# A change to a kernel

A Trainium2 kernel in raw Bass. Each change is traced through the code before it is run; then its result is given, and at the end why.

## The inputs

From the reference program:

~~~python
kernel_name = 'mk_conv_attn_hybrid_d2_conv_nchw512_r4_dbc99f'
~~~

The reference program's inputs, by name, type and shape:

~~~text
x: float32 [16, 128, 28, 28]
L0_conv_dw_w: float32 [128, 1, 3, 3]
L0_conv_dw_b: float32 [128]
L0_conv_bn1_g: float32 [128]
L0_conv_bn1_b: float32 [128]
L0_conv_bn1_m: float32 [128]
L0_conv_bn1_v: float32 [128]
L0_conv_pw_w: float32 [128, 128, 1, 1]
L0_conv_pw_b: float32 [128]
L0_conv_bn2_g: float32 [128]
L0_conv_bn2_b: float32 [128]
L0_conv_bn2_m: float32 [128]
L0_conv_bn2_v: float32 [128]
L1_attn_Wq: float32 [128, 128]
L1_attn_Wk: float32 [128, 128]
L1_attn_Wv: float32 [128, 128]
L1_ffn_Wr: float32 [128, 8]
L1_ffn_W1: float32 [8, 128, 512]
L1_ffn_b1: float32 [8, 512]
L1_ffn_W2: float32 [8, 512, 128]
L1_ffn_b2: float32 [8, 128]
~~~

## The kernel

This version passes the check below. Parts that the changes do not touch are left out, as marked.

~~~python
from contextlib import ExitStack
import concourse.bass as bass
from concourse import mybir
F32 = mybir.dt.float32
F16 = mybir.dt.float16
BF16 = mybir.dt.bfloat16
I32 = mybir.dt.int32
U32 = mybir.dt.uint32
ALU = mybir.AluOpType
ACT = mybir.ActivationFunctionType
AX = mybir.AxisListType
P = 128
IMAGES, SIDE = 16, 28
L = SIDE * SIDE
HALF = L // 2
TOKENS = IMAGES * L
TT, NT = 112, 7
PAD = SIDE + 2
TAPS = 9
EPS = 1e-5
GROUP = 4
DW_THRESH, PW_THRESH = 4.0, 0.001
Q_THRESH, K_THRESH, V_THRESH = 0.25, 0.25, 0.3
E, HID = 8, 512
FC = HID // P
WSCALE = 64.0
TILE = 256
REGION = TOKENS + TILE
TILES = (2 * TOKENS + E * (TILE - 1)) // TILE
LEAST_TILES = 2 * TOKENS // TILE
XROWS = E * REGION + (TILES - LEAST_TILES + 1) * TILE
ROW = 2 * P + 6
SKIP = 1.0e6
MAXT = TOKENS // TILE + 1
BANK = 512
DEEP = 4
LOOP_END = (TILES - 3) // DEEP
POOL_CONSTS = 25
W_LOADS = 18
CHANNEL_PARAMETERS = ("dw_b", "pw_b", "bn1_g", "bn1_b", "bn1_m", "bn1_v", "bn2_g", "bn2_b", "bn2_m", "bn2_v")
GN = 2 * NT
LOGITS = NT * P
NORMS = 2 * NT + 1
STEPS = IMAGES + 4
LOOP_FROM, LOOP_TO = 6, IMAGES - 2
SUM_PARTS = 7
DVE_STEPS = {"x": 4, "norm": 7, "z": 16}
def build(nc, a, out):
    xs = nc.dram_tensor("dispatched_rows", (XROWS, ROW // 2), U32, kind="Internal").ap()
    ys = nc.dram_tensor("expert_rows", (2 * TOKENS, P), F32, kind="Internal").ap()
    x_img = a["x"].rearrange("b c h w -> b c (h w)")
    out_img = out.rearrange("b c h w -> b c (h w)")
    with ExitStack() as ctx:
        def sb(name, shape, dt):
            return ctx.enter_context(nc.sbuf_tensor(name, shape, dt))
        def sem(name):
            return ctx.enter_context(nc.semaphore(name))
        psum = [ctx.enter_context(nc.psum_tensor(f"pair_{n}", [P, 2 * BANK], F32)) for n in "abcd"]
        pa, pb, pc, pd = psum
        ident = sb("ident", [P, P], F32)
        ident16 = sb("ident16", [P, P], F16)
        group_avg = sb("group_avg", [P, P], F32)
        before = sb("before", [P, P], BF16)
# ... lines 64 to 66 left out
        w_t = sb("w_t", [P, 4, P], F32)
        chan = sb("chan", [P, 10], F32)
        dw_w = sb("dw_w", [P, TAPS], F32)
        dw64 = sb("dw64", [P, TAPS], F32)
        tap_diag = sb("tap_diag", [P, 2, TAPS, P], F16)
        bn = sb("bn", [P, 2, 8], F32)
        wr = sb("wr", [P, E], F32)
        wr_c = sb("wr_c", [P, E], F32)
        avg_all = sb("avg_all", [P, P], F32)
        w1 = sb("w1", [P, 2, E * HID], F16)
# ... lines 77 to 84 left out
        xb_x1 = sb("xb_x1", [P, 4 * L], F32)
        xb = xb_x1[:, 0:2 * L].rearrange("p (u l) -> p u l", u=2)
        x1 = xb_x1[:, 2 * L:4 * L].rearrange("p (u l) -> p u l", u=2)
        xn64 = sb("xn64", [P, L], F32)
        padx = sb("padx", [P, 2, 2, PAD, PAD], F16)
        h1 = sb("h1", [P, L], F32)
        h2 = sb("h2", [P, L], F32)
        gs = sb("gs", [P, 32], F32)
        gst = sb("gst", [P, 12], F32)
        pw_masked = sb("pw_masked", [P, P], F32)
        st = sb("st", [TT, 2 * NT * 6], F32)
        ln = sb("ln", [TT, 5, 2 * NT], F32)
        var = sb("var", [P, NORMS], F32)
        root = sb("root", [P, NORMS], F32)
        newt = sb("newt", [P, 2, NORMS], F32)
        rstd = sb("rstd", [P, NORMS], F32)
        shift = sb("shift", [P, NORMS], F32)
# ... lines 102 to 106 left out
        sv = sb("sv", [TT, NT * P], BF16)
# ... lines 108 to 140 left out
        o = w2_place[:, 2 * NT * P:2 * NT * P + 2 * L].rearrange("p (u l) -> p u l", u=2)
        S = {n: sem(n) for n in (
            "w_loaded", "pool_const", "w_turned", "w_copied", "consts_ready", "bn_var", "bn_root",
            "dve_taps", "taps_ready", "dve_set", "b2_split", "b2_moved",
            "x_loaded_0", "x_loaded_1", "again_0", "again_1", "gstat_ready", "gmean_ready", "gvar_ready", "xn_ready", "xhi_ready", "xlo_ready", "conv_ready",
            "h1_ready", "pwm_ready", "pw_ready", "h2_ready", "x1_ready",
            "stats1_ready", "stats2_ready", "var_ready", "root_ready", "norm_ready",
            "t1_ready", "xn1_ready", "xnt_ready", "xt_ready",
            "q_ready", "k_ready", "v_ready", "sq_ready", "sk_ready", "sv_ready",
# ... lines 150 to 160 left out
        PAIRS = IMAGES // 2
        def some(value):
            return not (isinstance(value, int) and value <= 0)
        class Step:
            def __init__(self, k, j, u):
                self.k, self.j, self.u = k, j, u
            def image(self, d):
                if isinstance(self.k, int) and not 0 <= self.k - d < IMAGES:
                    return None
                return self.k - d, self.j + (self.u - d) // 2, (self.u - d) % 2
# ... lines 171 to 178 left out
        def tiles(eng, group):
            group(0, 0, DEEP)
            with eng.Fori(1, LOOP_END) as n:
                group(DEEP * n, n, DEEP)
            for t in range(DEEP * LOOP_END, TILES, DEEP):
                group(t, t // DEEP, min(DEEP, TILES - t))
        def table(engine, entries, t, count, most):
            if isinstance(t, int):
                count = min(count, TILES - t)
            return nc.values_load_multi_w_load_instructions(
                entries[0:1, bass.ds(t, count)], engines=[engine], min_val=0, max_val=most,
                skip_runtime_bounds_check_because="VectorE has bounded every entry of the tables")[1]
        def later(t, n, u, d):
            if isinstance(t, int) and t + d >= TILES:
                return None
            return t + d, n + (u + d) // DEEP, (u + d) % DEEP
# ... lines 195 to 215 left out
            def body(step):
                j = step.j
                if step.u == 0 and step.image(0):
                    if some(2 * j):
                        sp.wait_ge(S["w_lo_ready"], 2 * j)
                    sp.dma_start(w_stage[:, 0, :], a["L1_ffn_W1"][bass.ds(j, 1)].rearrange("a d h -> d (a h)")).then_inc(S["stage_loaded"], 16)
                    sp.dma_start(w_stage[:, 1, :].rearrange("p (f d) -> p f d", f=FC),
                                 a["L1_ffn_W2"][bass.ds(j, 1)].rearrange("a (f p) d -> p (a f) d", p=P)).then_inc(S["stage_loaded"], 16)
                if step.image(3):
                    i, _, u = step.image(3)
                    sp.wait_ge(S["t2_ready"], i + 1)
                    sp.dma_start(t2_all[:, bass.ds(i * L, L)], t2[:, u, :]).then_inc(S[f"t2_kept_{u}"], 16)
                    if not isinstance(i, int) or i + 2 < IMAGES:
                        sp.dma_start(x1[:, u, :], x_img[bass.ds(i + 2, 1)].rearrange("a c l -> c (a l)")).then_inc(S[f"again_{u}"], 16)
                if step.image(0) and (not isinstance(step.k, int) or step.k + 2 < IMAGES):
                    i, _, u = step.image(0)
                    sp.wait_ge(S["xn_ready"], i + 1)
                    sp.dma_start(xb[:, u, :], x_img[bass.ds(i + 2, 1)].rearrange("a c l -> c (a l)")).then_inc(S[f"x_loaded_{u}"], 16)
# ... lines 234 to 260 left out
            def load_y(i, j, u):
                if some(i - 1):
                    sp.wait_ge(S["ysum_ready"], i - 1)
                sp.dma_start(yl[:, u, :, :, :].rearrange("p t k d -> p t (k d)"),
                             y_img[bass.ds(i, 1)].rearrange("a p t d -> p (a t) d")).then_inc(S[f"yl_loaded_{u}"], 16)
# ... lines 266 to 271 left out
        def _(pool):
            G = nc.gpsimd
            done = [0]
            def const(ins):
                done[0] += 1
                ins.then_inc(S["pool_const"], 1)
            def settle():
                pool.wait_ge(S["pool_const"], done[0])
# ... lines 280 to 313 left out
            G.memset(pad_rows[:, :, 2 * P + 2:ROW].bitcast(F32), 0.0).then_inc(S["pad_ready"], 1)
            def gate(name, value):
                pool.wait_ge(S[name], value)
                pool.sem_inc(S["gates"], 1)
            rows_end = pool.to_reg(XROWS - 1)
            table_end = pool.to_reg(2 * TOKENS - 1)
            def body(step):
                if step.image(0):
                    i, _, u = step.image(0)
                    gate("xhi_ready", i + 1)
                    G.tensor_tensor(padx[:, 1, u, 1:1 + SIDE, 1:1 + SIDE], xn64[:, :].rearrange("p (h w) -> p h w", w=SIDE),
                                    padx[:, 0, u, 1:1 + SIDE, 1:1 + SIDE], ALU.subtract).then_inc(S["xlo_ready"], 1)
                if not step.image(4):
                    return
                i, j, u = step.image(4)
                pool.wait_ge(S["hi_ready"], i + 1)
                G.tensor_tensor(rows[:, u, :, P:2 * P], xf[:, :, :], rows[:, u, :, 0:P], ALU.subtract).then_inc(S["lo_ready"], 1)
                gate("lo_ready", i + 1)
                gate("rows_ready", i + 1)
                for t in range(NT):
                    for k in range(2):
                        pool.indirect_dma_start(
                            xs, bass.IndirectOffsetOnAxis(ap=pos[:, u, t, k:k + 1].bitcast(U32), axis=0),
                            rows[:, u, t, :].bitcast(U32), None, bounds_check=rows_end, oob_is_err=False).then_inc(S[f"sent_{u}"], 16)
            steps(pool, body)
            def store_tiles(t0, n, count):
                for u in range(count):
                    gate("y_copied", t0 + u + 1)
                    for s in range(2):
                        pool.indirect_dma_start(
                            ys, bass.IndirectOffsetOnAxis(ap=dest[:, u, s:s + 1].bitcast(U32), axis=0),
                            y[:, u, s, :], None, bounds_check=table_end, oob_is_err=False).then_inc(S[f"stored_{u}"], 16)
            tiles(pool, store_tiles)
        @block.tensor
        def _(pe):
            T = nc.tensor
# ... lines 350 to 353 left out
            last.then_inc(S["w_turned"], 1)
            T.transpose(pb[:, 0:E * FC], b1_raw[:, :], ident[0:E * FC, 0:E * FC]).then_inc(S["w_turned"], 1)
            T.matmul(pc[:, 0:E], avg_all[:], wr[:], start=True, stop=True).then_inc(S["w_turned"], 1)
            pe.wait_ge(S["w_copied"], 3)
            def group_mean(i):
                if some(i - 2):
                    pe.wait_ge(S["sk_ready"], i - 2)
                pe.wait_ge(S["gstat_ready"], i + 1)
                T.matmul(pc[:, 0:2], group_avg[:], gs[:, 8:10], start=True, stop=True).then_inc(S["gmean_ready"], 1)
            def conv(i, u, first, end):
                if first == 0:
                    if some(i):
                        pe.wait_ge(S["h2_ready"], i)
                    pe.wait_ge(S["taps_ready"], 1)
                    pe.wait_ge(S["xhi_ready"], i + 1)
                    pe.wait_ge(S["xlo_ready"], i + 1)
                for p in range(first, end):
                    tap, h = p // 2, p % 2
                    ky, kx = tap // 3, tap % 3
                    for m, (wp, xp) in enumerate(((0, 0), (0, 1), (1, 0))):
                        last = T.matmul(pa[:, h * BANK:h * BANK + HALF], tap_diag[:, wp, tap, :],
                                        padx[:, xp, u, ky + 14 * h:ky + 14 * h + 14, kx:kx + SIDE],
                                        start=(tap == 0 and m == 0), stop=(tap == TAPS - 1 and m == 2))
                if end == 2 * TAPS:
                    last.then_inc(S["conv_ready"], 1)
            def pointwise(i):
                pe.wait_ge(S["pwm_ready"], i + 1)
                pe.wait_ge(S["h1_ready"], i + 1)
                for h in range(2):
                    last = T.matmul(pa[:, h * BANK:h * BANK + HALF], pw_masked[:], h1[:, h * HALF:(h + 1) * HALF], start=True, stop=True)
                last.then_inc(S["pw_ready"], 1)
            def turn_x1(i, u):
                if some(NT * i - 1):
                    pe.wait_ge(S["seen_ready"], NT * i - 1)
                if some(i):
                    pe.wait_ge(S["xt_ready"], i)
                pe.wait_ge(S["x1_ready"], i + 1)
                for t in range(NT):
                    last = T.transpose(pb[0:TT, t * P:(t + 1) * P], x1[:, u, t * TT:(t + 1) * TT], ident[:])
                last.then_inc(S["t1_ready"], 1)
            def turn_xn(i):
                pe.wait_ge(S["xn1_ready"], i + 1)
                for t in range(NT):
                    last = T.transpose(pb[:, t * P:t * P + TT], xn[:, t, :], ident[0:TT, 0:TT])
                last.then_inc(S["xnt_ready"], 1)
            def project(i, w, ready):
                for c0, c1 in ((0, BANK), (BANK, L)):
                    last = T.matmul(pc[:, c0:c1], w_t[:, w, :], xt[:, c0:c1], start=True, stop=True)
                last.then_inc(S[ready], 1)
            def queries(step, i):
                if some(i):
                    pe.wait_ge(S["t2_ready"], i)
                if step.image(0):
                    pe.wait_ge(S["gvar_ready"], i + 3)
                pe.wait_ge(S["xt_ready"], i + 1)
                project(i, 0, "q_ready")
            def keys(i):
                pe.wait_ge(S["sq_ready"], i + 1)
                project(i, 1, "k_ready")
            def values(i):
                for t in range(NT):
                    last = T.matmul(pb[0:TT, t * P:(t + 1) * P], xt[:, t * TT:(t + 1) * TT], w_t[:, 2, :], start=True, stop=True)
                last.then_inc(S["v_ready"], 1)
# ... lines 417 to 466 left out
            def body(step):
                norm, cnv, add, att, moe = (step.image(d) for d in range(5))
                if norm:
                    group_mean(norm[0])
                if att:
                    scores(att[0], (0, 1, 2))
                if cnv:
                    conv(cnv[0], cnv[2], 0, 1)
                if att:
                    scores(att[0], (3,))
                if cnv:
                    conv(cnv[0], cnv[2], 1, 2)
                if att:
                    scores(att[0], (4,))
                if cnv:
                    conv(cnv[0], cnv[2], 2, 3)
                if att:
                    scores(att[0], (5, 6))
                if add:
                    turn_x1(add[0], add[2])
                if moe:
                    turn_t2(moe[0], moe[2])
                if cnv:
                    conv(cnv[0], cnv[2], 3, 6)
                if att:
                    attend(step, att[0])
                if cnv:
                    conv(cnv[0], cnv[2], 6, 14)
                if add:
                    turn_xn(add[0])
                if cnv:
                    conv(cnv[0], cnv[2], 14, 18)
                if add:
                    queries(step, add[0])
                    values(add[0])
                    keys(add[0])
                if cnv:
                    pointwise(cnv[0])
                if moe:
                    rank(moe[0])
            steps(pe, body)
            turned = pa[:].bitcast(F16)
            pe.wait_ge(S["tables_ready"], 1)
            pe.wait_ge(S["b2_moved"], 32)
            pe.wait_ge(S["w_lo_ready"], 2 * E)
            def turn(t, n, u):
# ... lines 513 to 574 left out
        def _(act):
            A = nc.scalar
# ... lines 577 to 579 left out
            act.wait_ge(S["pool_const"], POOL_CONSTS)
            act.wait_ge(S["bn_var"], 1)
            A.activation(bn[:, :, 1], bn[:, :, 0], ACT.Sqrt).then_inc(S["bn_root"], 1)
            def halves(pair):
                return pair[:, :].rearrange("p (h c) -> p h c", h=2)[:, :, 0:HALF]
            act.wait_ge(S["consts_ready"], 1)
            def group_norm(i, u):
                if some(i):
                    act.wait_ge(S["xlo_ready"], i)
                A.activation(xn64[:, :], xb[:, u, :], ACT.Identity, scale=gs[:, 22:23], bias=shift[:, GN:GN + 1]).then_inc(S["xn_ready"], 1)
                if some(i - 1):
                    act.wait_ge(S["conv_ready"], i - 1)
                act.wait_ge(S["xn_ready"], i + 1)
                A.activation(padx[:, 0, u, 1:1 + SIDE, 1:1 + SIDE], xn64[:, :].rearrange("p (h w) -> p h w", w=SIDE),
                             ACT.Identity).then_inc(S["xhi_ready"], 1)
            def first_relu(i):
                if some(i):
                    act.wait_ge(S["pw_ready"], i)
                act.wait_ge(S["conv_ready"], i + 1)
                A.activation(h1[:, :].rearrange("p (h c) -> p h c", h=2), halves(pa), ACT.Relu,
                             scale=bn[:, 0, 2:3], bias=bn[:, 0, 7:8]).then_inc(S["h1_ready"], 1)
            def second_relu(i):
                if some(i):
                    act.wait_ge(S["x1_ready"], i)
                act.wait_ge(S["pw_ready"], i + 1)
                A.activation(h2[:, :].rearrange("p (h c) -> p h c", h=2), halves(pa), ACT.Relu,
                             scale=bn[:, 1, 6:7], bias=bn[:, 1, 7:8]).then_inc(S["h2_ready"], 1)
            def layer_norm(out_, pair, n0, done):
                for t in range(NT):
                    last = A.activation(out_[:, t, :], pair[0:TT, t * P:(t + 1) * P], ACT.Identity,
                                        scale=rstd[0:TT, n0 + t:n0 + t + 1], bias=shift[0:TT, n0 + t:n0 + t + 1])
                last.then_inc(S[done], 1)
            def copy_xt(i):
                if some(i):
                    act.wait_ge(S["v_ready"], i)
                act.wait_ge(S["xnt_ready"], i + 1)
                A.activation(xt[:, :].rearrange("p (t k) -> p t k", k=TT), pb[:, 0:NT * P].rearrange("p (t k) -> p t k", k=P)[:, :, 0:TT],
                             ACT.Copy).then_inc(S["xt_ready"], 1)
            def see(i):
                for t in range(NT):
# ... lines 620 to 622 left out
                    act.wait_ge(S["score_ready"], i * NT + t + 1)
                    A.activation(seen[:, t * L + t * TT:(t + 1) * L], (pd, pb)[t % 2][0:TT, 0:L - t * TT], ACT.Sign).then_inc(S["seen_ready"], 1)
            def high_rows(i, j, u):
                if some(16 * 2 * NT * j):
                    act.wait_ge(S[f"sent_{u}"], 16 * 2 * NT * j)
                act.wait_ge(S["xn2_ready"], i + 1)
                A.activation(rows[:, u, :, 0:P], xf[:, :, :], ACT.Identity).then_inc(S["hi_ready"], 1)
            def high_weights(j):
                act.wait_ge(S["stage_loaded"], 32 * j + 32)
                A.activation(w1[:, 0, bass.ds(j * HID, HID)], w_stage[:, 0, :], ACT.Copy, scale=WSCALE).then_inc(S["w_hi_ready"], 1)
                A.activation(w2[:, 0, bass.ds(j * HID, HID)], w_stage[:, 1, :], ACT.Copy, scale=WSCALE).then_inc(S["w_hi_ready"], 1)
            def deviations(step):
                act.wait_ge(S["var_ready"], step.k + 1)
                A.activation(root[:, :], var[:, :], ACT.Sqrt).then_inc(S["root_ready"], 1)
                act.wait_ge(S["norm_ready"], step.k + 1)
            def body(step):
                norm, cnv, add, att, moe = (step.image(d) for d in range(5))
                if att:
                    see(att[0])
                if norm and step.u == 0:
                    high_weights(step.j)
                deviations(step)
                if add:
                    if some(add[0]):
                        act.wait_ge(S["xnt_ready"], add[0])
                    layer_norm(xn, pb, 0, "xn1_ready")
                if norm:
                    group_norm(norm[0], norm[2])
                if add:
                    copy_xt(add[0])
                if cnv:
                    first_relu(cnv[0])
                if moe:
                    if some(moe[0]):
                        act.wait_ge(S["lo_ready"], moe[0])
                    layer_norm(xf, pd, NT, "xn2_ready")
                    high_rows(*moe)
                if cnv:
                    second_relu(cnv[0])
# ... lines 662 to 664 left out
            def copy_turned(t, n, u):
                if some(FC * (t - 1)):
                    act.wait_ge(S["h_ready"], FC * (t - 1))
                act.wait_ge(S["xrt_ready"], t + 1)
                A.activation(xrt[:, u % 2, :, :].rearrange("p s k -> p (s k)"), turned[:, 2 * BANK * (u % 2):2 * BANK * (u % 2) + 4 * P],
                             ACT.Copy).then_inc(S["xrt_copied"], 1)
# ... lines 671 to 679 left out
            def gate_tanh(t, n, u):
                act.wait_ge(S["arg_ready"], t + 1)
                A.activation(small[:, u, 2, :], small[:, u, 1, :], ACT.Tanh).then_inc(S["tanh_ready"], 1)
# ... lines 683 to 708 left out
        def _(dve):
            V = nc.vector
            class Chain:
                def __init__(self, name, base):
                    self.name, self.base, self.n = name, base, 0
# ... lines 714 to 719 left out
            def bc_last(ap, n):
                return ap.rearrange("p (t k) -> p t k", k=1).broadcast_to([ap.shape[0], ap.shape[1], n])
            def bc_mid(ap, n):
                return ap.rearrange("p (k e) -> p k e", k=1).broadcast_to([ap.shape[0], n, ap.shape[1]])
            def newton(link, v, r, t0, t1, out_):
                link(V.reciprocal(out_, r))
                link(V.scalar_tensor_tensor(out=t0, in0=out_, scalar=-0.5, in1=out_, op0=ALU.mult, op1=ALU.mult))
                link(V.tensor_tensor(t1, t0, v, ALU.mult))
                link(V.scalar_tensor_tensor(out=out_, in0=t1, scalar=1.5, in1=out_, op0=ALU.add, op1=ALU.mult))
# ... lines 729 to 731 left out
            chan_bn = chan[:, 2:10].rearrange("p (l k) -> p l k", l=2)
            V.tensor_scalar(bn[:, :, 0], chan_bn[:, :, 3], EPS, None, ALU.add).then_inc(S["bn_var"], 1)
            dve.wait_ge(S["bn_root"], 1)
            dve.wait_ge(S["bn_var"], 1)
# ... lines 736 to 740 left out
            dve.wait_ge(S["w_turned"], 3)
            V.tensor_copy(w_t[:, :, :].rearrange("p n c -> p (n c)"), pa[:, 0:4 * P]).then_inc(S["w_copied"], 1)
            V.tensor_copy(b1[:, :], pb[:, 0:E * FC]).then_inc(S["w_copied"], 1)
            V.tensor_tensor(wr_c[:, :], wr[:, :], pc[:, 0:E], ALU.subtract).then_inc(S["w_copied"], 1)
            V.tensor_scalar(bn[:, 0, 2:3], bn[:, 0, 6:7], 1.0 / (WSCALE * WSCALE), None, ALU.mult).then_inc(S["consts_ready"], 1)
            def make_taps():
                link = Chain("dve_taps", 0)
                link(V.tensor_scalar(dw64[:, :], dw_w[:, :], WSCALE, None, ALU.mult))
                for tap in range(TAPS):
                    last = V.tensor_scalar(tap_diag[:, 0, tap, :], ident[:], dw64[:, tap:tap + 1], None, ALU.mult)
                link(last)
                for tap in range(TAPS):
                    last = V.scalar_tensor_tensor(out=tap_diag[:, 1, tap, :], in0=ident[:], scalar=dw64[:, tap:tap + 1],
                                                  in1=tap_diag[:, 0, tap, :], op0=ALU.mult, op1=ALU.subtract)
                last.then_inc(S["taps_ready"], 1)
            def group_sums(part, image):
                if not image:
                    return
                i, j, u = image
                stats = gst[:, :].rearrange("p (q k) -> p k q", k=3)
                if part == 0:
                    dve.wait_ge(S[f"x_loaded_{u}"], 16 * j + 16)
                    V.bn_stats(gst[:, 0:6], xb[:, u, 0:HALF])
                elif part == 1:
                    V.bn_stats(gst[:, 6:12], xb[:, u, HALF:L]).then_inc(S["dve_w"], 1)
                elif part == 2:
                    dve.wait_ge(S["dve_w"], 3 * i + 1)
                    V.tensor_tensor(gs[:, 0:4], stats[:, 1], stats[:, 1], ALU.mult).then_inc(S["dve_w"], 1)
                elif part == 3:
                    V.tensor_reduce(gs[:, 8:9], stats[:, 1], AX.X, ALU.add)
                elif part == 4:
                    dve.wait_ge(S["dve_w"], 3 * i + 2)
                    V.tensor_reduce(gs[:, 4:5], gs[:, 0:4], AX.X, ALU.add)
                elif part == 5:
                    V.tensor_reduce(gs[:, 5:6], stats[:, 2], AX.X, ALU.add).then_inc(S["dve_w"], 1)
                elif part == 6:
                    dve.wait_ge(S["dve_w"], 3 * i + 3)
                    V.scalar_tensor_tensor(out=gs[:, 9:10], in0=gs[:, 4:5], scalar=float(L // 4), in1=gs[:, 5:6],
                                           op0=ALU.mult, op1=ALU.add).then_inc(S["gstat_ready"], 1)
            def group_variance(i):
                dve.wait_ge(S["gmean_ready"], i + 1)
                V.tensor_scalar(gs[:, 14:15], pc[:, 0:1], 0.25, None, ALU.mult)
                V.tensor_scalar(gs[:, 15:16], pc[:, 1:2], 1.0 / L, EPS, ALU.mult, ALU.add)
                V.tensor_scalar(gs[:, 16:17], pc[:, 0:1], -0.25, None, ALU.mult).then_inc(S["gvar_ready"], 1)
                dve.wait_ge(S["gvar_ready"], i + 1)
                V.scalar_tensor_tensor(out=var[:, GN:GN + 1], in0=gs[:, 14:15], scalar=gs[:, 16:17], in1=gs[:, 15:16], op0=ALU.mult, op1=ALU.add)
            def token_stats(pair, n0, done):
                for t in range(NT):
                    last = V.bn_stats(st[:, 6 * (n0 + t):6 * (n0 + t) + 6], pair[0:TT, t * P:(t + 1) * P])
                last.then_inc(S[done], 1)
            def variances(link, step):
# ... lines 792 to 800 left out
                link(V.scalar_tensor_tensor(out=ln[:, 4, :], in0=ln[:, 3, :], scalar=P / 4.0, in1=ln[:, 2, :], op0=ALU.mult, op1=ALU.add))
                V.tensor_scalar(var[0:TT, 0:GN], ln[:, 4, :], 1.0 / P, EPS, ALU.mult, ALU.add).then_inc(S["var_ready"], 1)
            def scales(link, step):
                dve.wait_ge(S["root_ready"], step.k + 1)
                dve.wait_ge(S["var_ready"], step.k + 1)
                newton(link, var[:, :], root[:, :], newt[:, 0, :], newt[:, 1, :], rstd[:, :])
                if step.image(0):
                    V.tensor_scalar(gs[:, 22:23], rstd[:, GN:GN + 1], WSCALE, None, ALU.mult)
                    V.scalar_tensor_tensor(out=shift[:, GN:GN + 1], in0=gs[:, 16:17], scalar=WSCALE, in1=rstd[:, GN:GN + 1],
                                           op0=ALU.mult, op1=ALU.mult)
                V.scalar_tensor_tensor(out=shift[0:TT, 0:GN], in0=ln[:, 0, :], scalar=-0.5, in1=rstd[0:TT, 0:GN],
                                       op0=ALU.mult, op1=ALU.mult).then_inc(S["norm_ready"], 1)
            def mask_weights(i):
                link = Chain("dve_x", DVE_STEPS["x"] * i)
                dve.wait_ge(S["h1_ready"], i + 1)
                if some(i):
                    dve.wait_ge(S["pw_ready"], i)
                link(V.tensor_reduce(gs[:, 24:25], h1[:, :], AX.X, ALU.max))
                link(V.tensor_scalar(gs[:, 25:26], gs[:, 24:25], DW_THRESH, None, ALU.is_ge))
                V.tensor_scalar(pw_masked[:], w_t[:, 3, :], gs[:, 25:26], None, ALU.mult).then_inc(S["pwm_ready"], 1)
            def add_block(i, j, u):
                link = Chain("dve_x", DVE_STEPS["x"] * i + 2)
                dve.wait_ge(S["h2_ready"], i + 1)
                link(V.tensor_reduce(gs[:, 26:27], h2[:, :], AX.X, ALU.max))
                link(V.tensor_scalar(gs[:, 27:28], gs[:, 26:27], PW_THRESH, None, ALU.is_ge))
                assert link.n + 2 == DVE_STEPS["x"], link.n
                dve.wait_ge(S[f"again_{u}"], 16 * j + 16)
                V.scalar_tensor_tensor(out=x1[:, u, :], in0=h2[:, :], scalar=gs[:, 27:28], in1=x1[:, u, :],
                                       op0=ALU.mult, op1=ALU.add).then_inc(S["x1_ready"], 1)
            def spikes(out_, in_, i, threshold, ready, done):
                dve.wait_ge(S[ready], i + 1)
                V.tensor_scalar(out_, in_, threshold, None, ALU.is_ge).then_inc(S[done], 1)
            def hide_later(i):
                if some(NT * i + NT):
                    dve.wait_ge(S["seen_ready"], NT * i + NT)
                diag = seen.rearrange("p (t k) -> p t k", k=L + TT)[:, :, 0:TT]
                V.tensor_tensor(diag, diag, bc_mid(causal[0:TT, :], NT), ALU.mult).then_inc(S["tri_ready"], 1)
            def add_attention(i, j, u):
                if some(16 * j):
                    dve.wait_ge(S[f"t2_kept_{u}"], 16 * j)
                dve.wait_ge(S["att_ready"], i + 1)
                dve.wait_ge(S["x1_ready"], i + 1)
                V.tensor_tensor(t2[:, u, :].rearrange("p (h c) -> p h c", h=2), pc[:, :].rearrange("p (h c) -> p h c", h=2)[:, :, 0:HALF],
                                x1[:, u, :].rearrange("p (h c) -> p h c", h=2), ALU.add).then_inc(S["t2_ready"], 1)
            def rt3(k):
                return rt[:, k, :].rearrange("p (t e) -> p t e", e=E)
            def pick(link, values, best, out_mask, parts, image):
                link(V.tensor_reduce(rs[:, best, :], rt3(values), AX.X, ALU.max), parts[0], image)
                link(V.tensor_tensor(rt3(1), rt3(values), bc_last(rs[:, best, :], E), ALU.is_equal), parts[1], image)
                link(V.tensor_tensor(rt3(2), rt3(1), bc_mid(descend[0:TT, :], NT), ALU.mult), parts[2], image)
                link(V.tensor_reduce(rs[:, 3, :], rt3(2), AX.X, ALU.max), parts[3], image)
                link(V.tensor_tensor(rt3(out_mask), rt3(2), bc_last(rs[:, 3, :], E), ALU.is_equal), parts[4], image)
            def take_logits(i):
                V.tensor_copy(rt[:, 10, :], pd[0:TT, LOGITS:LOGITS + NT * E]).then_inc(S["logit_read"], 1)
            def route(i, j, u, following):
                link = Chain("dve_z", DVE_STEPS["z"] * i)
                dve.wait_ge(S["logit_read"], i + 1)
                dve.wait_ge(S["norm_ready"], i + 5)
                link(V.tensor_tensor(rt3(0), rt3(10), bc_last(rstd[0:TT, NT:2 * NT], E), ALU.mult), 0, following)
                pick(link, 0, 0, 4, (1, 2, 3, 4, 5), following)
                link(V.scalar_tensor_tensor(out=rt[:, 5, :], in0=rt[:, 4, :], scalar=-3.0e38, in1=rt[:, 0, :], op0=ALU.mult, op1=ALU.add), 6, following)
                pick(link, 5, 2, 6, (None,) * 5, None)
                V.tensor_tensor(chosen[:, 0:NT * E], rt[:, 4, :], rt[:, 6, :], ALU.add).then_inc(S["chosen_ready"], 1)
                if some(16 * 2 * NT * j):
                    dve.wait_ge(S[f"sent_{u}"], 16 * 2 * NT * j)
                fields = rows[:, u, :, 2 * P:ROW].bitcast(F32)
                V.tensor_scalar(fields[:, :, 0], token[:, :], 2.0, None, ALU.mult)
                V.tensor_scalar(fields[:, :, 1], rs[:, 3, :], -1.0, float(E), ALU.mult, ALU.add)
                V.tensor_tensor(fields[:, :, 2], rs[:, 2, :], rs[:, 0, :], ALU.subtract)
                link(V.tensor_scalar(token[:, :], token[:, :], float(L), None, ALU.add))
                return link
            def place(link, i, u):
                dve.wait_ge(S["rank_ready"], i + 1)
                link(V.tensor_tensor(rt3(7), pd[0:TT, 0:NT * E].rearrange("p (t e) -> p t e", e=E), bc_mid(base[0:TT, :], NT), ALU.add))
                V.tensor_tensor(base[:, :], base[:, :], pd[:, NT * E:(NT + 1) * E], ALU.add).then_inc(S["rank_read"], 1)
                dve.wait_ge(S["rank_read"], i + 1)
                V.tensor_tensor(rt3(8), rt3(4), rt3(7), ALU.mult)
                link(V.tensor_tensor(rt3(9), rt3(6), rt3(7), ALU.mult))
                V.tensor_reduce(rs[:, 10, :], rt3(8), AX.X, ALU.add)
                link(V.tensor_reduce(rs[:, 11, :], rt3(9), AX.X, ALU.add))
                V.tensor_copy(pos[:, u, :, :].rearrange("p t k -> p k t"), rs[:, 10:12, :]).then_inc(S["rows_ready"], 1)
                assert link.n == DVE_STEPS["z"], link.n
            def low_weights(j):
                dve.wait_ge(S["w_hi_ready"], 2 * j + 2)
                for w, stage in ((w1, 0), (w2, 1)):
                    V.scalar_tensor_tensor(out=w[:, 1, bass.ds(j * HID, HID)], in0=w_stage[:, stage, :], scalar=WSCALE,
                                           in1=w[:, 0, bass.ds(j * HID, HID)], op0=ALU.mult, op1=ALU.subtract).then_inc(S["w_lo_ready"], 1)
            def body(step):
                norm, cnv, add, att, moe = (step.image(d) for d in range(5))
                following = step.image(-1) if not isinstance(step.k, int) or step.k + 1 < IMAGES else None
                norm_link = Chain("dve_norm", DVE_STEPS["norm"] * step.k)
                if norm:
                    group_variance(norm[0])
                if att:
                    hide_later(att[0])
                if add:
                    dve.wait_ge(S["t1_ready"], add[0] + 1)
                    token_stats(pb, 0, "stats1_ready")
                if moe:
                    dve.wait_ge(S["t2t_ready"], moe[0] + 1)
                    token_stats(pd, NT, "stats2_ready")
                    take_logits(moe[0])
                variances(norm_link, step)
                scales(norm_link, step)
                if att:
                    add_attention(*att)
                if norm and step.u == 1:
                    low_weights(step.j)
                if isinstance(step.k, int) and step.k == 0:
                    make_taps()
                if moe:
                    z_link = route(*moe, following)
                else:
                    for part in range(SUM_PARTS):
                        group_sums(part, following)
                if add:
                    spikes(sq[:, :], pc[:, 0:L], add[0], Q_THRESH, "q_ready", "sq_ready")
                if cnv:
                    mask_weights(cnv[0])
                if add:
                    spikes(sv[:, :], pb[0:TT, 0:NT * P], add[0], V_THRESH, "v_ready", "sv_ready")
                    spikes(sk[:, :], pc[:, 0:L], add[0], K_THRESH, "k_ready", "sk_ready")
                if moe:
                    place(z_link, moe[0], moe[2])
                if cnv:
                    add_block(*cnv)
                assert norm_link.n == DVE_STEPS["norm"], norm_link.n
# ... lines 928 to 972 left out
            def gv(u, h):
                return g[:, u % 2, 2 * h:2 * h + 2, :].rearrange("p f k -> p (f k)")
            def gate(t, n, u):
                dve.wait_ge(S["tanh_ready"], t + 1)
                V.tensor_scalar(small[:, u, 3, :], small[:, u, 2, :], 0.5 / WSCALE, 0.5 / WSCALE, ALU.mult, ALU.add).then_inc(S["gate_ready"], 1)
            def gated(t, n, u):
                dve.wait_ge(S["y_ready"], t + 1)
                dve.wait_ge(S["gate_ready"], t + 1)
                b0 = (u % 2) * BANK
                V.tensor_tensor(y[:, u, :, :], pd[:, b0:b0 + 2 * P].rearrange("p (s c) -> p s c", s=2),
                                bc_last(small[:, u, 3, :], P), ALU.mult).then_inc(S["y_copied"], 1)
# ... lines 984 to 999 left out
            def sum_rows(i, j, u):
                if some(i - 1):
                    dve.wait_ge(S["yt_ready"], i - 1)
                dve.wait_ge(S[f"yl_loaded_{u}"], 16 * j + 16)
                V.tensor_tensor(ysum[:, u, :, :], yl[:, u, :, 0, :], yl[:, u, :, 1, :], ALU.add).then_inc(S["ysum_ready"], 1)
            def add_rows(i, j, u):
                dve.wait_ge(S["yt_ready"], i + 1)
                if some(16 * j):
                    dve.wait_ge(S[f"out_{u}"], 16 * j)
                V.tensor_tensor(o[:, u, :].rearrange("p (t k) -> p t k", k=TT), (pa, pb)[u][:, 0:NT * P].rearrange("p (t k) -> p t k", k=P)[:, :, 0:TT],
                                t2_all[:, bass.ds(i * L, L)].rearrange("p (t k) -> p t k", k=TT), ALU.add).then_inc(S["o_ready"], 1)
# ... lines 1011 to 1021 left out
_INS = ["x"] + ["L0_conv_" + n for n in ("dw_w", "dw_b", "bn1_g", "bn1_b", "bn1_m", "bn1_v", "pw_w", "pw_b", "bn2_g", "bn2_b", "bn2_m", "bn2_v")] \
    + ["L1_attn_" + n for n in ("Wq", "Wk", "Wv")] + ["L1_ffn_" + n for n in ("Wr", "W1", "b1", "W2", "b2")]
def kernel(**inputs):
# ... lines 1025 to 1030 left out
    for name in _INS:
        v = _np.ascontiguousarray(inputs[name])
        arrays[f"in_{name}"] = v
        args[name] = nc.dram_tensor(f"in_{name}", v.shape, _mybir.dt.from_np(v.dtype), kind="ExternalInput").ap()
    shape = tuple(inputs["x"].shape)
    out = nc.dram_tensor("out_0", shape, _mybir.dt.float32, kind="ExternalOutput").ap()
# ... lines 1037 to 1040 left out
~~~

## The check

Each version is built for the chip and then run in the instruction-level simulator with its race detector on. The run must end, and the outputs must be finite and agree with the reference within bounds. A version can fail by a data race, a semaphore race, a deadlock, NaN or inf, wrong values, a read of memory that it has not written, or a refusal by the build. The simulator fills memory that was never written with NaN and refuses most reads of bytes that still belong to an earlier tile. The race detector takes semaphore waits and drains, with what follows from them, as order. Queue order serves between TensorE's matmuls and transposes, except in the row-tile case below; on another engine it does not order a compute instruction's write after an earlier compute instruction's read, whatever the distance. It also counts as data races, when nothing orders them, two engines on one PSUM bank and 32-partition quadrant, reads included; two matmuls from different row tiles of one tiling mode into one bank and quadrant; and two Pool instructions in which different Q7 cores both read or both write the same 16 partitions, the cores being counted from each operand's start partition. A wait on an engine's compute instruction covers its earlier compute instructions. Most reads of SBUF or PSUM bytes last written under another tensor's name are refused, padding included.

## Change 1, to the kernel above

~~~diff
--- before.py
+++ after.py
@@ -17,6 +17,10 @@
 TT, NT = 112, 7
 PAD = SIDE + 2
 TAPS = 9
+Q = 4
+QL = L // Q
+QROWS = SIDE // Q
+B = P // Q
 EPS = 1e-5
 GROUP = 4
 DW_THRESH, PW_THRESH = 4.0, 0.001
@@ -57,6 +61,9 @@
             return ctx.enter_context(nc.semaphore(name))
         psum = [ctx.enter_context(nc.psum_tensor(f"pair_{n}", [P, 2 * BANK], F32)) for n in "abcd"]
         pa, pb, pc, pd = psum
+        quarters = pa[:, :].rearrange("p (b s c) -> p b s c", b=2, s=2)[:, :, :, 0:QL]
+        def quarter_at(n):
+            return n % 2 * BANK + n // 2 * (BANK // 2)
         ident = sb("ident", [P, P], F32)
         ident16 = sb("ident16", [P, P], F16)
         group_avg = sb("group_avg", [P, P], F32)
@@ -67,9 +74,14 @@
         w_t = sb("w_t", [P, 4, P], F32)
         chan = sb("chan", [P, 10], F32)
         dw_w = sb("dw_w", [P, TAPS], F32)
-        dw64 = sb("dw64", [P, TAPS], F32)
-        tap_diag = sb("tap_diag", [P, 2, TAPS, P], F16)
+        fold = sb("fold", [P, B], F32)
+        same = sb("same", [P, Q, B], F32)
+        own = sb("own", [P, Q], F32)
+        tap_diag = sb("tap_diag", [P, TAPS, B], F32)
         bn = sb("bn", [P, 2, 8], F32)
+        bn_own = sb("bn_own", [P, 2, Q], F32)
+        bn_q = sb("bn_q", [P, 2, Q], F32)
+        pw_q = sb("pw_q", [P, Q, P], F32)
         wr = sb("wr", [P, E], F32)
         wr_c = sb("wr_c", [P, E], F32)
         avg_all = sb("avg_all", [P, P], F32)
@@ -85,13 +97,13 @@
         xb_x1 = sb("xb_x1", [P, 4 * L], F32)
         xb = xb_x1[:, 0:2 * L].rearrange("p (u l) -> p u l", u=2)
         x1 = xb_x1[:, 2 * L:4 * L].rearrange("p (u l) -> p u l", u=2)
-        xn64 = sb("xn64", [P, L], F32)
-        padx = sb("padx", [P, 2, 2, PAD, PAD], F16)
-        h1 = sb("h1", [P, L], F32)
+        padx = sb("padx", [P, 2, PAD, PAD], F32)
+        h1 = sb("h1", [P, Q, QL], F32)
         h2 = sb("h2", [P, L], F32)
         gs = sb("gs", [P, 32], F32)
+        live = sb("live", [P, 3, Q], F32)
         gst = sb("gst", [P, 12], F32)
-        pw_masked = sb("pw_masked", [P, P], F32)
+        pw_masked = sb("pw_masked", [P, Q, P], F32)
         st = sb("st", [TT, 2 * NT * 6], F32)
         ln = sb("ln", [TT, 5, 2 * NT], F32)
         var = sb("var", [P, NORMS], F32)
@@ -141,9 +153,9 @@
         o = w2_place[:, 2 * NT * P:2 * NT * P + 2 * L].rearrange("p (u l) -> p u l", u=2)
         S = {n: sem(n) for n in (
             "w_loaded", "pool_const", "w_turned", "w_copied", "consts_ready", "bn_var", "bn_root",
-            "dve_taps", "taps_ready", "dve_set", "b2_split", "b2_moved",
-            "x_loaded_0", "x_loaded_1", "again_0", "again_1", "gstat_ready", "gmean_ready", "gvar_ready", "xn_ready", "xhi_ready", "xlo_ready", "conv_ready",
-            "h1_ready", "pwm_ready", "pw_ready", "h2_ready", "x1_ready",
+            "fold_ready", "same_ready", "own_ready", "pw_spread", "taps_ready", "dve_set", "pe_gates", "b2_split", "b2_moved",
+            "x_loaded_0", "x_loaded_1", "again_0", "again_1", "gstat_ready", "gmean_ready", "gvar_ready", "xn_ready", "conv_half", "conv_ready",
+            "h1_ready", "live_ready", "live_folded", "pwm_ready", "pw_half", "pw_ready", "h2_ready", "x1_ready",
             "stats1_ready", "stats2_ready", "var_ready", "root_ready", "norm_ready",
             "t1_ready", "xn1_ready", "xnt_ready", "xt_ready",
             "q_ready", "k_ready", "v_ready", "sq_ready", "sk_ready", "sv_ready",
@@ -318,11 +330,6 @@
             rows_end = pool.to_reg(XROWS - 1)
             table_end = pool.to_reg(2 * TOKENS - 1)
             def body(step):
-                if step.image(0):
-                    i, _, u = step.image(0)
-                    gate("xhi_ready", i + 1)
-                    G.tensor_tensor(padx[:, 1, u, 1:1 + SIDE, 1:1 + SIDE], xn64[:, :].rearrange("p (h w) -> p h w", w=SIDE),
-                                    padx[:, 0, u, 1:1 + SIDE, 1:1 + SIDE], ALU.subtract).then_inc(S["xlo_ready"], 1)
                 if not step.image(4):
                     return
                 i, j, u = step.image(4)
@@ -355,6 +362,16 @@
             T.transpose(pb[:, 0:E * FC], b1_raw[:, :], ident[0:E * FC, 0:E * FC]).then_inc(S["w_turned"], 1)
             T.matmul(pc[:, 0:E], avg_all[:], wr[:], start=True, stop=True).then_inc(S["w_turned"], 1)
             pe.wait_ge(S["w_copied"], 3)
+            pe.wait_ge(S["own_ready"], 1)
+            for n in range(Q):
+                T.matmul(psum[n][:, 0:P], same[n * B:(n + 1) * B, :, :].rearrange("p q b -> p (q b)"), w_t[n * B:(n + 1) * B, 3, :],
+                         start=True, stop=True, tile_position=(n * B, 0))
+            T.matmul(pa[:, BANK:BANK + 2 * Q], same[:, :, :].rearrange("p q b -> p (q b)"), bn_own[:, :, :].rearrange("p l q -> p (l q)"),
+                     start=True, stop=True).then_inc(S["pw_spread"], 1)
+            pe.wait_ge(S["w_copied"], 5)
+            def gate(name, value):
+                pe.wait_ge(S[name], value)
+                pe.sem_inc(S["pe_gates"], 1)
             def group_mean(i):
                 if some(i - 2):
                     pe.wait_ge(S["sk_ready"], i - 2)
@@ -363,24 +380,36 @@
             def conv(i, u, first, end):
                 if first == 0:
                     if some(i):
-                        pe.wait_ge(S["h2_ready"], i)
-                    pe.wait_ge(S["taps_ready"], 1)
-                    pe.wait_ge(S["xhi_ready"], i + 1)
-                    pe.wait_ge(S["xlo_ready"], i + 1)
-                for p in range(first, end):
-                    tap, h = p // 2, p % 2
+                        gate("h2_ready", i)
+                    gate("taps_ready", 1)
+                    gate("xn_ready", i + 1)
+                for n in range(first, end):
+                    half, tap = n // TAPS, n % TAPS
+                    if n == TAPS:
+                        gate("conv_half", i + 1)
                     ky, kx = tap // 3, tap % 3
-                    for m, (wp, xp) in enumerate(((0, 0), (0, 1), (1, 0))):
-                        last = T.matmul(pa[:, h * BANK:h * BANK + HALF], tap_diag[:, wp, tap, :],
-                                        padx[:, xp, u, ky + 14 * h:ky + 14 * h + 14, kx:kx + SIDE],
-                                        start=(tap == 0 and m == 0), stop=(tap == TAPS - 1 and m == 2))
+                    for c in (2 * half, 2 * half + 1):
+                        for q in range(Q):
+                            last = T.matmul(pa[q * B:(q + 1) * B, quarter_at(c):quarter_at(c) + QL], tap_diag[c * B:(c + 1) * B, tap, :],
+                                            padx[c * B:(c + 1) * B, u, ky + QROWS * q:ky + QROWS * q + QROWS, kx:kx + SIDE],
+                                            start=(tap == 0), stop=(tap == TAPS - 1), tile_position=(c * B, q * B))
+                    if n == TAPS - 1:
+                        last.then_inc(S["conv_half"], 1)
                 if end == 2 * TAPS:
                     last.then_inc(S["conv_ready"], 1)
+            def fold_live(i):
+                pe.wait_ge(S["live_ready"], i + 1)
+                T.matmul(pa[:, QL:QL + Q], same[:, :, :].rearrange("p q b -> p (q b)"), live[:, 1, :], start=True, stop=True).then_inc(S["live_folded"], 1)
             def pointwise(i):
-                pe.wait_ge(S["pwm_ready"], i + 1)
-                pe.wait_ge(S["h1_ready"], i + 1)
-                for h in range(2):
-                    last = T.matmul(pa[:, h * BANK:h * BANK + HALF], pw_masked[:], h1[:, h * HALF:(h + 1) * HALF], start=True, stop=True)
+                gate("pwm_ready", i + 1)
+                for half in range(2):
+                    if half == 1:
+                        last.then_inc(S["pw_half"], 1)
+                        gate("pw_half", i + 1)
+                    for c in range(Q):
+                        for q in (2 * half, 2 * half + 1):
+                            last = T.matmul(pa[:, quarter_at(q):quarter_at(q) + QL], pw_masked[q * B:(q + 1) * B, c, :], h1[q * B:(q + 1) * B, c, :],
+                                            start=(c == 0), stop=(c == Q - 1), tile_position=(q * B, 0))
                 last.then_inc(S["pw_ready"], 1)
             def turn_x1(i, u):
                 if some(NT * i - 1):
@@ -499,6 +528,9 @@
                 if add:
                     queries(step, add[0])
                     values(add[0])
+                if cnv:
+                    fold_live(cnv[0])
+                if add:
                     keys(add[0])
                 if cnv:
                     pointwise(cnv[0])
@@ -580,29 +612,24 @@
             act.wait_ge(S["pool_const"], POOL_CONSTS)
             act.wait_ge(S["bn_var"], 1)
             A.activation(bn[:, :, 1], bn[:, :, 0], ACT.Sqrt).then_inc(S["bn_root"], 1)
-            def halves(pair):
-                return pair[:, :].rearrange("p (h c) -> p h c", h=2)[:, :, 0:HALF]
             act.wait_ge(S["consts_ready"], 1)
             def group_norm(i, u):
-                if some(i):
-                    act.wait_ge(S["xlo_ready"], i)
-                A.activation(xn64[:, :], xb[:, u, :], ACT.Identity, scale=gs[:, 22:23], bias=shift[:, GN:GN + 1]).then_inc(S["xn_ready"], 1)
                 if some(i - 1):
                     act.wait_ge(S["conv_ready"], i - 1)
-                act.wait_ge(S["xn_ready"], i + 1)
-                A.activation(padx[:, 0, u, 1:1 + SIDE, 1:1 + SIDE], xn64[:, :].rearrange("p (h w) -> p h w", w=SIDE),
-                             ACT.Identity).then_inc(S["xhi_ready"], 1)
+                A.activation(padx[:, u, 1:1 + SIDE, 1:1 + SIDE], xb[:, u, :].rearrange("p (h w) -> p h w", w=SIDE),
+                             ACT.Identity, scale=rstd[:, GN:GN + 1], bias=shift[:, GN:GN + 1]).then_inc(S["xn_ready"], 1)
             def first_relu(i):
                 if some(i):
                     act.wait_ge(S["pw_ready"], i)
                 act.wait_ge(S["conv_ready"], i + 1)
-                A.activation(h1[:, :].rearrange("p (h c) -> p h c", h=2), halves(pa), ACT.Relu,
-                             scale=bn[:, 0, 2:3], bias=bn[:, 0, 7:8]).then_inc(S["h1_ready"], 1)
+                for c in range(Q):
+                    last = A.activation(h1[:, c, :], pa[:, quarter_at(c):quarter_at(c) + QL], ACT.Relu, scale=bn_q[:, 0, c:c + 1], bias=bn_q[:, 1, c:c + 1])
+                last.then_inc(S["h1_ready"], 1)
             def second_relu(i):
                 if some(i):
                     act.wait_ge(S["x1_ready"], i)
                 act.wait_ge(S["pw_ready"], i + 1)
-                A.activation(h2[:, :].rearrange("p (h c) -> p h c", h=2), halves(pa), ACT.Relu,
+                A.activation(h2[:, :].rearrange("p (s b c) -> p b s c", s=2, b=2), quarters, ACT.Relu,
                              scale=bn[:, 1, 6:7], bias=bn[:, 1, 7:8]).then_inc(S["h2_ready"], 1)
             def layer_norm(out_, pair, n0, done):
                 for t in range(NT):
@@ -742,17 +769,20 @@
             V.tensor_copy(w_t[:, :, :].rearrange("p n c -> p (n c)"), pa[:, 0:4 * P]).then_inc(S["w_copied"], 1)
             V.tensor_copy(b1[:, :], pb[:, 0:E * FC]).then_inc(S["w_copied"], 1)
             V.tensor_tensor(wr_c[:, :], wr[:, :], pc[:, 0:E], ALU.subtract).then_inc(S["w_copied"], 1)
-            V.tensor_scalar(bn[:, 0, 2:3], bn[:, 0, 6:7], 1.0 / (WSCALE * WSCALE), None, ALU.mult).then_inc(S["consts_ready"], 1)
-            def make_taps():
-                link = Chain("dve_taps", 0)
-                link(V.tensor_scalar(dw64[:, :], dw_w[:, :], WSCALE, None, ALU.mult))
-                for tap in range(TAPS):
-                    last = V.tensor_scalar(tap_diag[:, 0, tap, :], ident[:], dw64[:, tap:tap + 1], None, ALU.mult)
-                link(last)
-                for tap in range(TAPS):
-                    last = V.scalar_tensor_tensor(out=tap_diag[:, 1, tap, :], in0=ident[:], scalar=dw64[:, tap:tap + 1],
-                                                  in1=tap_diag[:, 0, tap, :], op0=ALU.mult, op1=ALU.subtract)
-                last.then_inc(S["taps_ready"], 1)
+            V.tensor_reduce(fold[:, :], ident[:].rearrange("p (q b) -> p b q", q=Q), AX.X, ALU.add).then_inc(S["fold_ready"], 1)
+            V.tensor_reduce(own[:, :], ident[:].rearrange("p (q b) -> p q b", q=Q), AX.X, ALU.add).then_inc(S["fold_ready"], 1)
+            dve.wait_ge(S["fold_ready"], 2)
+            V.tensor_copy(same[:, :, :], bc_mid(fold[:, :], Q)).then_inc(S["same_ready"], 1)
+            V.tensor_tensor(bn_own[:, 0, :], own[:, :], bn[:, 0, 6:7].broadcast_to([P, Q]), ALU.mult)
+            dve.wait_ge(S["same_ready"], 1)
+            V.tensor_tensor(bn_own[:, 1, :], own[:, :], bn[:, 0, 7:8].broadcast_to([P, Q]), ALU.mult).then_inc(S["own_ready"], 1)
+            V.tensor_tensor(tap_diag[:, :, :], bc_mid(fold[:, :], TAPS), bc_last(dw_w[:, :], B), ALU.mult).then_inc(S["taps_ready"], 1)
+            dve.wait_ge(S["pw_spread"], 1)
+            for n in range(Q):
+                V.tensor_copy(pw_q[:, n, :], psum[n][:, 0:P])
+            V.tensor_copy(bn_q[:, :, :].rearrange("p l q -> p (l q)"), pa[:, BANK:BANK + 2 * Q]).then_inc(S["w_copied"], 2)
+            dve.wait_ge(S["w_copied"], 5)
+            dve.sem_inc(S["consts_ready"], 1)
             def group_sums(part, image):
                 if not image:
                     return
@@ -805,19 +835,21 @@
                 dve.wait_ge(S["var_ready"], step.k + 1)
                 newton(link, var[:, :], root[:, :], newt[:, 0, :], newt[:, 1, :], rstd[:, :])
                 if step.image(0):
-                    V.tensor_scalar(gs[:, 22:23], rstd[:, GN:GN + 1], WSCALE, None, ALU.mult)
-                    V.scalar_tensor_tensor(out=shift[:, GN:GN + 1], in0=gs[:, 16:17], scalar=WSCALE, in1=rstd[:, GN:GN + 1],
-                                           op0=ALU.mult, op1=ALU.mult)
+                    V.tensor_tensor(shift[:, GN:GN + 1], gs[:, 16:17], rstd[:, GN:GN + 1], ALU.mult)
                 V.scalar_tensor_tensor(out=shift[0:TT, 0:GN], in0=ln[:, 0, :], scalar=-0.5, in1=rstd[0:TT, 0:GN],
                                        op0=ALU.mult, op1=ALU.mult).then_inc(S["norm_ready"], 1)
-            def mask_weights(i):
+            def find_live(i):
                 link = Chain("dve_x", DVE_STEPS["x"] * i)
                 dve.wait_ge(S["h1_ready"], i + 1)
+                link(V.tensor_reduce(live[:, 0, :], h1[:, :, :], AX.X, ALU.max))
+                V.tensor_scalar(live[:, 1, :], live[:, 0, :], DW_THRESH, None, ALU.is_ge).then_inc(S["live_ready"], 1)
+            def mask_weights(i):
+                link = Chain("dve_x", DVE_STEPS["x"] * i + 1)
+                dve.wait_ge(S["live_folded"], i + 1)
                 if some(i):
                     dve.wait_ge(S["pw_ready"], i)
-                link(V.tensor_reduce(gs[:, 24:25], h1[:, :], AX.X, ALU.max))
-                link(V.tensor_scalar(gs[:, 25:26], gs[:, 24:25], DW_THRESH, None, ALU.is_ge))
-                V.tensor_scalar(pw_masked[:], w_t[:, 3, :], gs[:, 25:26], None, ALU.mult).then_inc(S["pwm_ready"], 1)
+                link(V.tensor_scalar(live[:, 2, :], pa[:, QL:QL + Q], 0.5, None, ALU.is_ge))
+                V.tensor_tensor(pw_masked[:, :, :], pw_q[:, :, :], bc_last(live[:, 2, :], P), ALU.mult).then_inc(S["pwm_ready"], 1)
             def add_block(i, j, u):
                 link = Chain("dve_x", DVE_STEPS["x"] * i + 2)
                 dve.wait_ge(S["h2_ready"], i + 1)
@@ -906,8 +938,6 @@
                     add_attention(*att)
                 if norm and step.u == 1:
                     low_weights(step.j)
-                if isinstance(step.k, int) and step.k == 0:
-                    make_taps()
                 if moe:
                     z_link = route(*moe, following)
                 else:
@@ -916,9 +946,12 @@
                 if add:
                     spikes(sq[:, :], pc[:, 0:L], add[0], Q_THRESH, "q_ready", "sq_ready")
                 if cnv:
+                    find_live(cnv[0])
+                if add:
+                    spikes(sv[:, :], pb[0:TT, 0:NT * P], add[0], V_THRESH, "v_ready", "sv_ready")
+                if cnv:
                     mask_weights(cnv[0])
                 if add:
-                    spikes(sv[:, :], pb[0:TT, 0:NT * P], add[0], V_THRESH, "v_ready", "sv_ready")
                     spikes(sk[:, :], pc[:, 0:L], add[0], K_THRESH, "k_ready", "sk_ready")
                 if moe:
                     place(z_link, moe[0], moe[2])
~~~

### Trace

1. The hunks, in order.
- Constants: Q=4, QL=196, QROWS=7, B=32.
- `quarters` and `quarter_at(n)`: quarter n sits in bank n%2 of `pa`, at offset 0 or 256 floats.
- Buffers: `dw64` and `xn64` go. `fold`, `same`, `own`, `bn_own`, `bn_q`, `pw_q` and `live` come in. `tap_diag`, `padx`, `h1` and `pw_masked` are reshaped.
- Semaphores: three go, nine come in.
- Pool: the low-half subtraction is removed.
- PE: a setup spread, a `gate`, a row- and column-tiled conv, `fold_live`, and a row-tiled pointwise.
- ACT: `group_norm` becomes one op, `first_relu` four ops, and `second_relu` reads quarters.
- DVE: new setup, shift without WSCALE, `find_live` split off from `mask_weights`, and `sv` moved ahead of the mask.

2. Space. Bytes per partition removed: 36 + 3136 + (4608-1152) = 6628. Added: 128+512+16+32+32+2048+48 plus 1536 for `pw_masked` = 4352. `padx` stays at 7200. The total shrinks by 2276.

3. Setup values. `fold[p,b]` sums ident over q, so it is 1 where p%32==b. `own[p,q]` is 1 where p//32==q. The spread for n gives `psum[n][q*32+b, o]` = w_t[n*32+b,3,o], copied to `pw_q[:, n, :]`. The bn matmul gives bn_q[q*32+b, l, c] = bn value of channel c*32+b. The layouts match their later use.

4. Setup order on DVE. Are `bn[:,0,6:8]`, `fold` and `same` settled when read? `dve.wait_ge(S["fold_ready"], 2)` follows the bn writes in queue and covers them and both reduces. `own_ready` is raised by the second `bn_own` write and covers `same` and the first `bn_own`. PE waits for it, and for `w_copied` 3, before overwriting pa, pb and pc.

5. Setup row tiles. Tile n writes the first bank of `psum[n]`, four different banks. The bn matmul uses pa's second bank. No bank is shared. `pw_spread` on the last matmul covers all of them. DVE copies, and PE waits for 5 before it writes PSUM again.

6. `then_inc(S["w_copied"], 2)` on a vector copy: 3+2=5, so both waits for 5 are met. The Trainium skill's overview says compute semaphores increment by 1, which makes 2 unusual. No printed build rule refuses it, and it stays a residual risk. The wait for 3 on PE precedes `pw_spread`, so the jump cannot race with it.

7. Conv values. Block c, quarter q: the stationary operand is `tap_diag[c*B:(c+1)*B, tap, :]`, which is fold times dw_w, 32x32. The moving operand is rows ky+7q to ky+7q+6 of padx, 7x28=196. The last row for q=3, ky=2 is 2+21+6=29, inside PAD=30. The output is partitions 32q and up, columns quarter_at(c). Position (32c, 32q) agrees with both start partitions.

8. Could two row tiles meet in one bank and quadrant? In half 0, c=0 uses bank 0 and c=1 uses bank 1. In half 1, c=2 uses bank 0 at 256 and c=3 uses bank 1 at 256. Row tiles 0 and 2 share a bank, so order is needed. n=8 raises `conv_half` on its last matmul (c=1, q=3), and n=9 begins with `gate("conv_half", i + 1)`. Both fall in segment 6..14, and a wait on that matmul covers the earlier ones. For image 0 the wait is for 1, for image 15 it is for 16.

9. Accumulation bits. The start of c=2, tap 0 clears bank 0 in that quadrant. The skill's PSUM page says that clears bits and leaves data. Quarter 0 has already had tap 8, so nothing is lost. Different q are different quadrants.

10. `first_relu` waits `conv_ready` and reads column block c with `bn_q[:, 0, c]`, channel c*32+b. `h1[q*32+b, c, :]` results. The old 1/4096 scale matched the x64 on taps and on input, and both are gone: `scale=rstd`, shift = -mean*rstd. The scaling is consistent.

11. `fold_live` writes pa[:, 196:200], bank 0, the gap after quarter 0. ACT could still be reading bank 0. However, PE waits `live_ready`, which DVE raises after waiting `h1_ready`, and that is raised by ACT's last op. Ordered by transitivity.

12. Liveness values. The fold sums over the four quarters, so each partition q*32+b gets the count for channel c*32+b. `is_ge` 0.5 equals "max over the image reaches 4". `pw_masked` multiplies `pw_q[:, c, :]` by it.

13. Pointwise. The h1 wait was removed, but `pwm_ready` follows live_folded, live_ready and h1_ready. DVE's read of bank 0 is linked before the multiply, so PE's write comes later. Quarter q is row tile q: half 0 uses banks 0 and 1, half 1 reuses them after `gate("pw_half", i + 1)`. The c loop accumulates within one row tile. Output column quarter_at(q) is quarter q of the image. `second_relu` maps (b, s) to h2 quarter 2s+b, which equals n with n%2=b and n//2=s.

14. Rewrites. `h1` is rewritten after `pw_ready` i. `live[:,0]` waits h1_ready i+1, which follows pw_ready i and thereby the previous DVE reads. `live[:,1]` was read by the previous fold, whose completion DVE waited for. `live[:,2]` and `pw_masked` wait `pw_ready`. The next conv waits `h2_ready`, so ACT is off pa. Image 0 rests on `w_copied` 5.

15. Removed waits: xhi and xlo. padx interior: ACT waits conv_ready i-1 before reusing slot u, and PE waits xn_ready. Borders: Pool's memset is in left-out lines. ACT waits `pool_const` 25 before writing, and PE follows through xn_ready. Whether that memset suits the new 4-D shape cannot be seen. The reload of `xb` waits `xn_ready`, now raised by the op that reads xb. `rstd[:,GN]` is rewritten after `root_ready`, an ACT op later than group_norm.

16. Deadlock question for the new order. PE: queries, values, fold_live, keys, pointwise. DVE: sq, find_live, sv, mask, sk. fold_live needs find_live, which needs q_ready (already issued) and h1. mask needs the fold. sk needs keys, which needs sq. ACT reaches first_relu after copy_xt, on earlier PE work. No cycle.

17. Chain count. find_live makes 1 link, mask_weights starts at base+1 and makes 1, and add_block starts at 2 with `link.n + 2 == 4`. This agrees with DVE_STEPS x=4.

18. Operands. ACT output and input are [P,2,2,196], within four dimensions. GpSimd does not touch PSUM. The changed PSUM writes are fp32. Shapes for `bc_mid(fold, 9)` and `bc_last(dw_w, 32)` are both [P,9,32].

19. Weighing. No printed line yields a fault. The riskiest access is row tiles 2 and 3 reusing the banks of tiles 0 and 1, closed by `gate("conv_half", i + 1)` and `gate("pw_half", i + 1)`. Left over are the increment by 2 and the unseen padx memset. The version is expected to pass.

Verdict before the run: it passes the check (chance of passing: 82 in 100).

### Result

The version passed the check. It also gave the right result on a Trainium2 chip.

## Why change 1 passed

A near version failed with a data race:

~~~text
PsumBankConflict: PSUM bank conflict (core 0): PE WRITE(pair_a) and the earlier PE WRITE(pair_a) both use PSUM bank 0, partitions 0-31, and nothing orders them: the earlier instruction is PE instruction #78 and engine PE is only synchronized with PE instructions through #12. PSUM collision: two Tensor Engine matmuls from different row tiles (stationary operands at SBUF partitions 0 and 64, tiling mode 32x32) write the same PSUM bank quadrant (partitions 0-31 and 0-31) without ordering. The PE array runs different row tiles of one tiling mode concurrently; on trn2 this is NRT error 1004 (PSUM_COLLISION) at 4 or more fp32 columns per matmul and silently wrong sums at 1-2 columns.
[cut]
~~~

From that version to this one:

~~~diff
--- before.py
+++ after.py
@@ -155,6 +155,6 @@
             "w_loaded", "pool_const", "w_turned", "w_copied", "consts_ready", "bn_var", "bn_root",
             "fold_ready", "same_ready", "own_ready", "pw_spread", "taps_ready", "dve_set", "pe_gates", "b2_split", "b2_moved",
-            "x_loaded_0", "x_loaded_1", "again_0", "again_1", "gstat_ready", "gmean_ready", "gvar_ready", "xn_ready", "conv_ready",
-            "h1_ready", "live_ready", "live_folded", "pwm_ready", "pw_ready", "h2_ready", "x1_ready",
+            "x_loaded_0", "x_loaded_1", "again_0", "again_1", "gstat_ready", "gmean_ready", "gvar_ready", "xn_ready", "conv_half", "conv_ready",
+            "h1_ready", "live_ready", "live_folded", "pwm_ready", "pw_half", "pw_ready", "h2_ready", "x1_ready",
             "stats1_ready", "stats2_ready", "var_ready", "root_ready", "norm_ready",
             "t1_ready", "xn1_ready", "xnt_ready", "xt_ready",
@@ -386,4 +386,6 @@
                 for n in range(first, end):
                     half, tap = n // TAPS, n % TAPS
+                    if n == TAPS:
+                        gate("conv_half", i + 1)
                     ky, kx = tap // 3, tap % 3
                     for c in (2 * half, 2 * half + 1):
@@ -392,4 +394,6 @@
                                             padx[c * B:(c + 1) * B, u, ky + QROWS * q:ky + QROWS * q + QROWS, kx:kx + SIDE],
                                             start=(tap == 0), stop=(tap == TAPS - 1), tile_position=(c * B, q * B))
+                    if n == TAPS - 1:
+                        last.then_inc(S["conv_half"], 1)
                 if end == 2 * TAPS:
                     last.then_inc(S["conv_ready"], 1)
@@ -400,4 +404,7 @@
                 gate("pwm_ready", i + 1)
                 for half in range(2):
+                    if half == 1:
+                        last.then_inc(S["pw_half"], 1)
+                        gate("pw_half", i + 1)
                     for c in range(Q):
                         for q in (2 * half, 2 * half + 1):
~~~

The easiest place to break is the second half of the conv. `quarter_at(0)` is 0 and `quarter_at(2)` is 256. Channel blocks c=0 and c=2, whose stationary operands start at partitions 0 and 64, therefore both write bank 0 of `pa`, and for q=0 both write partitions 0-31.

The rule stands in the message and on the Trainium skill's PSUM page: matmuls from different row tiles of one tiling mode may not write one bank and quadrant at once, and software must order them. TensorE queue order does not serve there.

The near version lacked `last.then_inc(S["conv_half"], 1)` at tap 8 and `gate("conv_half", i + 1)` at n=9. Its message names exactly this: `pair_a`, bank 0, operands at partitions 0 and 64, mode 32x32, with PE synchronized only through #12 while the earlier write was #78. The individual taps are not named.

Here the increment sits on the last matmul of n=8, and a wait on it covers the earlier ones. c=1 and c=3 share bank 1 and are ordered by the same wait.

Pointwise has the same hazard, with row tiles q=0 and q=2 in bank 0. Its outputs span 128 columns of the array, so the 32x32 message is not about it. `gate("pw_half", i + 1)` orders it; a version lacking only that gate was not run.

The trace in hindsight. The forecast was right. Step 8 decided it, placing c=0 and c=2 in bank 0 and closing the pair with the `conv_half` increment at n=8 and the gate at n=9; step 13 does the same for pointwise. Recounted: 6628 bytes out, 4352 in, 2276 net; three semaphores removed, nine added; last padded row 29.



Step 6 left the increment of 2 on a vector copy open; the build, the simulator and the chip run took it. Step 15 rested on the left-out Pool memset of the `padx` border; the finite, correct outputs settle that doubt for this version.

To carry over. When a matmul is split into row tiles, list each tile's PSUM bank and partition quadrant, and for every two different row tiles of one tiling mode that share both, look for a wait or an explicit drain that orders the earlier tile's last matmul before the later tile's first, since TensorE queue order does not serve there.
